# A change to a kernel

A Trainium2 kernel in raw Bass. Each change is traced through the code before it is run; then its result is given, and at the end why.

## The inputs

The reference program's inputs, by name, type and shape:

~~~text
x: float32 [2, 128, 128]
ctx_1024: float32 [2, 2048, 128]
mask_BxSxS2_bk0: bool [2, 128, 2048]
L0_xattn_Wq: float32 [128, 1024]
L0_xattn_Wkv: float32 [128, 2048]
L0_xattn_Wo: float32 [1024, 128]
L0_xattn_bo: float32 [128]
L0_attn_W_DQ: float32 [128, 32]
L0_attn_W_UQ: float32 [32, 128]
L0_attn_W_QR: float32 [32, 64]
L0_attn_W_DKV: float32 [128, 32]
L0_attn_W_UK: float32 [32, 128]
L0_attn_W_UV: float32 [32, 128]
L0_attn_W_KR: float32 [128, 4]
L0_attn_W_O: float32 [128, 128]
L0_ffn_Wr: float32 [128, 8]
L0_ffn_br: float32 [8]
L0_ffn_W1: float32 [8, 128, 512]
L0_ffn_W2: float32 [8, 512, 128]
L1_xattn_Wq: float32 [128, 128]
L1_xattn_Wkv: float32 [256, 128]
L1_xattn_Wo: float32 [128, 128]
L1_xattn_nbias: float32 [1]
L1_attn_W_q: float32 [128, 128]
L1_attn_W_k: float32 [128, 128]
L1_attn_W_v: float32 [128, 128]
L1_attn_b_q: float32 [128]
L1_attn_b_k: float32 [128]
L1_attn_b_v: float32 [128]
L1_ffn_gate_w: float32 [16, 128]
L1_ffn_expert_bias: float32 [16]
L1_ffn_w_gate: float32 [16, 128, 128]
L1_ffn_w_up: float32 [16, 128, 128]
L1_ffn_w_down: float32 [16, 128, 128]
L1_ffn_shared_gate_w: float32 [128, 128]
L1_ffn_shared_up_w: float32 [128, 128]
L1_ffn_shared_down_w: float32 [128, 128]
~~~

## The kernel

This version passes the check below. Parts that the changes do not touch are left out, as marked.

~~~python
from contextlib import ExitStack
import math
import numpy as np
import concourse.bass as bass
from concourse import mybir
F32 = mybir.dt.float32
F32R = mybir.dt.float32r
I32 = mybir.dt.int32
U8 = mybir.dt.uint8
ALU = mybir.AluOpType
ACT = mybir.ActivationFunctionType
AX = mybir.AxisListType
P = 128
B = 2
S = 128
T = B * S
D = 128
CTX = 2048
NBLK = CTX // P
H = 16
DH = 64
QUAD = 4
NQ = B * H // QUAD
CH = CTX // 512
SCALE0 = DH ** -0.5
LAT = 32
DC = D // H
DR = DC // 2
HR = 32
CLIP = 80.0
SCALE_MLA = 1.0 / math.sqrt(DC + DR)
E0 = 8
FF = 512
NF = FF // P
DA = D // H
SCALE1 = 1.0 / math.sqrt(DA)
BIG = 1.0e38
TINY = 1e-32
SCALE_SA = 1.0 / math.sqrt(D)
E1 = 16
TOPK = 8
ROUTE_SCALE = 2.826
EPS = 1e-5
RSQRT_SEED = 0x5F3759DF
WARM = 8
INPUTS = {
# ... lines 47 to 58 left out
    def __init__(self, nc, start, end):
        self.nc, self.at, self.end = nc, start, end
    def take(self, name, shape, dt=F32):
        size = int(np.prod(shape[1:])) * (1 if dt == U8 else 4)
        t = self.nc.alloc_sbuf_tensor_at(name, list(shape), dt, offset=self.at)
        self.at += -(-size // 32) * 32
        assert self.at <= self.end, (name, self.at - self.end)
        return t
def build(nc, ins, out):
    with ExitStack() as ctx:
        def sem(name):
            return ctx.enter_context(nc.semaphore(name))
        def bc(ap, axis, n):
            ap = ap.unsqueeze(axis)
            shape = list(ap.shape)
            shape[axis] = n
            return ap.to_broadcast(shape)
        start = -(-nc.sbuf_base // 32) * 32
        end = nc.sbuf_usable_end
        A = Arena(nc, start, end)
# ... lines 79 to 81 left out
        ident = A.take("ident_sb", (P, P))
# ... lines 83 to 101 left out
        xb = A.take("xb", (P, B, D))
# ... lines 103 to 109 left out
        A = Arena(nc, stage, end)
# ... lines 111 to 124 left out
        A = Arena(nc, probs_at + QUAD * CTX * 4, qk_at)
# ... lines 126 to 131 left out
        A = Arena(nc, stage, probs_at)
        w1 = A.take("w1_sb", (P, E0, FF))
        w2 = A.take("w2_sb", (P, NF, E0, D))
        A = Arena(nc, stage, probs_at)
# ... lines 136 to 140 left out
        A = Arena(nc, probs_at, qk_at)
# ... lines 142 to 145 left out
        qr = A.take("qr", (P, 4, T))
        kr_at = A.at
        kr = A.take("kr", (P, 4, T))
        ropet_at = A.at
        ropet = A.take("ropet", (P, 4, T))
        ropek = A.take("ropek", (P, T))
        vx = A.take("vx", (P, B, H, HR))
        qbd_m = A.take("qbd_m", (P, B, 4, 4, S))
# ... lines 154 to 157 left out
        A = Arena(nc, qr_at, kr_at)
        oTm = A.take("oTm", (P, B, 4, S))
        A = Arena(nc, ropet_at, qk_at)
        attn_m = A.take("attn_m", (P, B, H, DC))
        attn_mT = A.take("attn_mT", (P, T))
        A = Arena(nc, probs_at, qk_at)
        kstack = A.take("kstack", (P, 4, B * CTX), F32R)
        A = Arena(nc, probs_at, qk_at)
# ... lines 166 to 181 left out
        A = Arena(nc, qk_at, ctx_at)
# ... lines 183 to 185 left out
        A = Arena(nc, qk_at, ctx_at)
        xm = A.take("xm", (P, B, E0, S))
        g0 = A.take("g0", (P, NF, T))
        yw = A.take("yw", (P, E0, D))
        A = Arena(nc, qk_at, ctx_at)
        qbd = A.take("qbd", (P, B, 4, 4, S), F32R)
        A = Arena(nc, ctx_at, end)
# ... lines 193 to 195 left out
        A = Arena(nc, ctx_at, end)
# ... lines 197 to 202 left out
        A = Arena(nc, attn0_at, attn0_at + B * H * DH * 4)
        wk_mla = A.take("wk_mla_sb", (P, 5, P))
        A2 = Arena(nc, attn0_at, attn0_at + B * H * DH * 4)
        diag = A2.take("diag", (P, B, E0, S))
        A2 = Arena(nc, attn0_at, attn0_at + B * H * DH * 4)
        q1 = A2.take("q1", (P, 4, T))
        q1s = A2.take("q1s", (P, 4, T), F32R)
        p_first = Arena(nc, attn0_at, stage).take("p_first", (P, 1024))
        A = Arena(nc, attn0_at + B * H * DH * 4, wo0_at)
# ... lines 212 to 216 left out
        ps = ctx.enter_context(nc.psum_tensor("ps", [P, 8, 512], F32))
# ... lines 218 to 233 left out
        kc_read, kr_done, q_terms, qbd_m_dve, qbd_m_pool = (
            sem("kc_read"), sem("kr_done"), sem("q_terms"), sem("qbd_m_dve"), sem("qbd_m_pool"))
# ... lines 236 to 240 left out
        rt_psum, rt_z, rt_e, diag_done = sem("rt_psum"), sem("rt_z"), sem("rt_e"), sem("diag_done")
        xm_psum, xm_act, xm_dve = sem("xm_psum"), sem("xm_act"), sem("xm_dve")
        h0_psum, g0_done, y0_psum = sem("h0_psum"), sem("g0_done"), sem("y0_psum")
        kv_psum, kv_act, k1_split = sem("kv_psum"), sem("kv_act"), sem("k1_split")
        q1s_done, qbd_pool = sem("q1s_done"), sem("qbd_pool")
        cap_big, cap_done = sem("cap_big"), sem("cap_done")
        q1_psum, q1_done, qbd_done = sem("q1_psum"), sem("q1_done"), sem("qbd_done")
# ... lines 248 to 258 left out
        def turn_bank(n):
            return 4 + n % 2 if n < TAIL else (n - TAIL) % 4
        def qk_pair(t, n):
            return t[:, 2 * n:2 * n + 2, :, :].rearrange("p h b s -> p (h b s)")
        def ctx_chunk(i):
            part, c = i // 4, i % 4
            b, nat = part // 2, part % 2
            cols = slice(c * 512, (c + 1) * 512)
            raw = (ctxT_raw0, ctx_raw0)[nat][:, cols] if b == 0 else ctx_raw1[:, nat, cols]
            if nat:
                rows = slice(b * NBLK + 4 * c, b * NBLK + 4 * c + 4)
                hi_t, lo_t = (t[:, rows, :].rearrange("p k d -> p (k d)") for t in (ctx_hi, ctx_lo))
            else:
                hi_t, lo_t = (t[:, b * CTX + c * 512:b * CTX + (c + 1) * 512] for t in (ctxT_hi, ctxT_lo))
            return hi_t, lo_t, raw, load[("ctxT0", "ctx0", "ctxT1", "ctx1")[part]]
        def place_q(engine, j):
            rows = slice(HR * j, HR * j + HR)
            view = "p g (b s) -> p b g s"
            return engine.tensor_tensor(qbd_m[rows, :, :, j, :], qr[rows, :, :].rearrange(view, b=B),
                                        ropet[rows, :, :].rearrange(view, b=B), ALU.add)
        def spread_q(engine, c):
            b, g = c // 4, c % 4
            return engine.tensor_tensor(qbd[:, b, g, :, :], bc(q1s[:, g, b * S:(b + 1) * S], 1, 4),
                                        bc(headsel[:], 2, S), ALU.mult)
        NHS = B * H
        NB0 = NQ * NBLK
        LAG = 3
        TAIL = NB0 - NBLK
        UNITS = NBLK // 2
        COMBOS = B * 4
        NU = COMBOS * UNITS
        NKV = B * CTX // 512
        DOWN_LAG = 4
        FILL = [[("v", i) for i in range(4)],
                [("k", i) for i in range(3)],
                [("k", i) for i in range(3, 7)],
                [("k", 7)] + [("v", i) for i in range(4, NKV)]]
        EP = (E1 + 2) // 2
        def c_of(m):
            return m // UNITS
        def is_first(m):
            return m % UNITS == 0
        def nth(m):
            return m - m // UNITS
        block = ctx.enter_context(nc.Block())
        @block.sync
        def _(sp):
            def get(dst, name, s, src=None):
                sp.dma_start(dst, ins[name] if src is None else src).then_inc(load[s], 16)
            get(x[:], "x_tok", "x")
            get(ident[:], "ident", "x")
            get(wq0[:, 0:2 * P], "wq0", "wqk0", ins["wq0"][:, 0:2 * P])
            get(wk0_t[:, 0:QUAD, :], "wk0_t", "wqk0", ins["wk0_t"][:, 0:QUAD, :])
# ... lines 312 to 338 left out
            sp.wait_ge(mo_proj, 1)
            sp.wait_ge(kv_act, 2 * NKV)
            sp.wait_ge(k1_split, NKV)
            for t in range(4):
                part = k1_lo if t % 2 else k1_hi
                for g in range(4):
                    sp.dma_start(kstack[32 * t:32 * t + 32, g, :].bitcast(F32),
                                 part[32 * g:32 * g + 32, :].bitcast(F32)).then_inc(load["kstack"], 16)
            sp.wait_ge(y0_psum, 2 * B)
            get(wg[:], "wg", "exp1")
            get(wu[:], "wu", "exp1")
# ... lines 350 to 360 left out
        def _(pe):
            mm = nc.tensor.matmul
            def turn_xn(layer):
                pe.wait_ge(xn_ready, layer + 1)
                for b in range(B):
                    last = nc.tensor.transpose(ps[:, 5, b * S:(b + 1) * S], xn[:, b, :], ident[:])
                last.then_inc(xnT_psum, 1)
                pe.wait_ge(xnT_ready, layer + 1)
            def keep_warm(bank, count):
                for _ in range(count):
                    mm(ps[:, bank, 0:T], zeros[:, 0:P], zeros[:], start=True, stop=True)
# ... lines 372 to 375 left out
            def make_q(i):
                pe.wait_ge(load[f"wqk{min(i, 1)}"], 32)
                for t in range(2):
                    last = mm(ps[:, 4, t * T:(t + 1) * T], wq0[:, (2 * i + t) * P:(2 * i + t + 1) * P], xnT[:],
                              start=True, stop=True)
                last.then_inc(q0_psum, 1)
            def make_qk(n):
                pe.wait_ge(q0_sb, n // 2 + 1)
                if n >= 2:
                    pe.wait_ge(qk_lo_done, n - 1)
                for j in range(2):
                    last = mm(ps[:, 6 + n % 2, j * T:(j + 1) * T], wk0_t[:, 2 * n + j, :],
                              q0T[:, n // 2 % 2, n % 2, :], start=True, stop=True)
                last.then_inc(qk_psum, 1)
# ... lines 390 to 432 left out
            def project_v(q):
                pe.wait_ge(u_copied, q + 1)
                if q == 0:
                    pe.wait_ge(load["vo0"], 32)
                for j in range(QUAD):
                    h = (q % QUAD) * QUAD + j // 2 * 2
                    last = mm(ps[:, 6 + q % 2, j * P:(j + 1) * P], u_sb[:, j * S:(j + 1) * S],
                              wv0[:, h * DH:(h + 2) * DH], start=True, stop=True)
                last.then_inc(o_psum, 1)
# ... lines 442 to 479 left out
            made = [0]
            def fill(gap):
                for kind, i in FILL[gap]:
                    n = made[0]
                    if n >= 2:
                        pe.wait_ge(kv_act, n - 1)
                    if kind == "k":
                        last = mm(ps[:, 6 + n % 2, :], wkvo1[:, 0, :], ctxT_raw2[:, i * 512:(i + 1) * 512],
                                  start=True, stop=True)
                    else:
                        for r in range(4):
                            at = (4 * i + r) * P
                            last = mm(ps[:, 6 + n % 2, r * P:(r + 1) * P], ctxT_raw2[:, at:at + P],
                                      wkvo1[:, 1, :], start=True, stop=True)
                    last.then_inc(kv_psum, 1)
                    made[0] += 1
# ... lines 496 to 515 left out
            last.then_inc(vm_psum, 1)
            pe.wait_ge(kc_read, 1)
            for g in range(4):
                last = mm(ps[:, g // 2, (g % 2) * T:(g % 2 + 1) * T], wq_mla[:, 1, g, :], lat_sb[:],
                          start=True, stop=True)
            last.then_inc(qsw_psum, 1)
            fill(1)
            pe.wait_ge(kr_done, 1)
            pe.wait_ge(qbd_m_dve, 1)
            pe.wait_ge(qbd_m_pool, 1)
            for b in range(B):
                for g in range(4):
                    if b and g % 2 == 0:
                        pe.wait_ge(ms_clip, g // 2 + 1)
                    last = mm(ps[:, g, :], kr[:, g, b * S:(b + 1) * S],
                              qbd_m[:, b, g, :, :].rearrange("p j s -> p (j s)"), start=True, stop=True)
                    if g % 2:
                        last.then_inc(ms_psum, 1)
            pe.wait_ge(vm_done, 1)
            for b in range(B):
                for g in range(4):
                    if g % 2 == 0:
                        pe.wait_ge(ms_masked, 2 * b + g // 2 + 1)
                    for j in range(4):
                        last = mm(ps[HR * j:HR * j + HR, 4 + b, g * S:(g + 1) * S], vx[:, b, 4 * g + j, :],
                                  pm[:, b, g, j, :], start=True, stop=True)
                last.then_inc(mo_psum, 1)
            for b in range(B):
# ... lines 544 to 546 left out
                for g in range(4):
                    last = nc.tensor.transpose(ps[:, b, g * P:(g + 1) * P], oTm[:, b, g, :], ident[:])
                last.then_inc(mo_turned, 1)
            for b in range(B):
                pe.wait_ge(mo_norm, b + 1)
                last = nc.tensor.transpose(ps[:, 2, b * S:(b + 1) * S],
                                           attn_m[:, b, :, :].rearrange("p h d -> p (h d)"), ident[:])
            last.then_inc(mo_turned2, 1)
            pe.wait_ge(mo_T2, 1)
            for b in range(B):
                last = mm(ps[:, 3, b * D:(b + 1) * D], attn_mT[:, b * S:(b + 1) * S], wo_mla[:],
                          start=True, stop=True)
            last.then_inc(mo_proj, 1)
            fill(2)
            turn_xn(2)
            for b in range(B):
                last = mm(ps[:, 4, b * E0:(b + 1) * E0], xnT[:, b * S:(b + 1) * S], wr_sb[:],
                          start=True, stop=True)
            last.then_inc(rt_psum, 1)
            fill(3)
            pe.wait_ge(diag_done, 1)
            for b in range(B):
                for eh in range(2):
                    mm(ps[:, 2 * b + eh, :], xn[:, b, :],
                       diag[:, b, 4 * eh:4 * eh + 4, :].rearrange("p e s -> p (e s)"),
                       start=True, stop=True).then_inc(xm_psum, 1)
            pe.wait_ge(load["w1"], 16)
            pe.wait_ge(xm_act, 2)
            pe.wait_ge(xm_dve, 2)
            pe.wait_ge(kv_act, 2 * NKV)
            for f in range(NF):
                for e in range(E0):
                    last = mm(ps[:, 6 + f // 2, (f % 2) * T:(f % 2 + 1) * T], w1[:, e, f * P:(f + 1) * P],
                              xm[:, :, e, :], start=(e == 0), stop=(e == E0 - 1))
                last.then_inc(h0_psum, 1)
            pe.wait_ge(load["w2"], 16)
            pe.wait_ge(g0_done, NF)
            for b in range(B):
                for eh in range(2):
                    for f in range(NF):
                        last = mm(ps[:, 2 * b + eh, :], g0[:, f, b * S:(b + 1) * S],
                                  w2[:, f, 4 * eh:4 * eh + 4, :].rearrange("p e d -> p (e d)"),
                                  start=(f == 0), stop=(f == NF - 1))
                    last.then_inc(y0_psum, 1)
            keep_warm(4, 14)
            turn_xn(3)
# ... lines 593 to 596 left out
            def scores1(m):
# ... lines 598 to 600 left out
                    if is_first(m - 3):
                        pe.wait_ge(relu_done, c_of(m - 3) + 1)
                    else:
                        pe.wait_ge(w1_done, nth(m - 3))
                if m == 0:
                    pe.wait_ge(qbd_done, 1)
                elif u == 0:
                    pe.wait_ge(qbd_pool, c)
                for i in range(2):
                    at = b * CTX + (2 * u + i) * P
                    for a in range(2):
                        dst = ps[:, 2 * (m % 3) + a, :].rearrange("p (h i s) -> p h i s", h=2, i=2)[:, :, i, :]
                        last = mm(dst, kstack[:, g, at:at + P], qbd[:, b, g, 2 * a:2 * a + 2, :],
# ... lines 614 to 687 left out
            def gate_up(i):
                if i >= 2:
                    pe.wait_ge(h1_done, i - 1)
                for w, weights in enumerate((wg, wu)):
                    for r in range(2):
                        e = 2 * i + r
                        if e <= E1:
                            last = mm(ps[:, 2 * (i % 2) + w, r * T:(r + 1) * T], weights[:, e, :], xnT[:],
                                      start=True, stop=True)
                last.then_inc(gu_psum, 1)
            def down(e):
                if e >= 3:
                    pe.wait_ge(y1_added, e - 2)
                pe.wait_ge(h1_done, e // 2 + 1)
                for b in range(B):
                    last = mm(ps[:, (4, 5, 7)[e % 3], b * D:(b + 1) * D], hT1[:, e, b * S:(b + 1) * S],
                              wd[:, e, :], start=True, stop=True)
                last.then_inc(y1_psum, 1)
# ... lines 706 to 713 left out
        def _(act):
            def copy(dst, src):
                return nc.scalar.activation(dst, src, ACT.Copy)
            def copy_xnT(layer):
                act.wait_ge(xnT_psum, layer + 1)
                copy(xnT[:], ps[:, 5, 0:T]).then_inc(xnT_ready, 1)
            def split(i):
                hi_t, _, raw, loaded = ctx_chunk(i)
                act.wait_ge(loaded, 16)
                copy(hi_t, raw).then_inc(splitT_hi, 1)
            def copy_q(i):
                act.wait_ge(q0_psum, i + 1)
                copy(q0T[:, i % 2, :, :].rearrange("p a t -> p (a t)"), ps[:, 4, :]).then_inc(q0_sb, 1)
            def make_qk(i):
                for n in range(2 * i, 2 * i + 2):
                    act.wait_ge(qk_psum, n + 1)
                    copy(qk_pair(qk_hi, n), ps[:, 6 + n % 2, :]).then_inc(qk_hi_done, 1)
# ... lines 731 to 737 left out
            def hi(n):
                act.wait_ge(turned, n + 1)
                if n >= 3:
                    act.wait_ge(pv_done, n - 2)
                copy(pT_hi[:, n % 3, :], ps[:, turn_bank(n), :]).then_inc(hi_done, 1)
            def exp_half(hs, p):
                q, j = hs // QUAD, hs % QUAD
                act.wait_ge(maxed, hs + 1)
                if hs == QUAD and p == 0:
                    act.wait_ge(split_lo, 12)
                if q >= 2 and j == 0 and p == 0:
                    act.wait_ge(turned, NBLK * (q - 1))
                nc.scalar.activation(
                    probs[:, q % 2, j, p * 1024:(p + 1) * 1024].rearrange("p (a n) -> p a n", a=2),
                    ps[:, 2 * p:2 * p + 2, :], ACT.Exp, bias=nmax[:, hs % 2:hs % 2 + 1], scale=SCALE0,
                    accum_out=rowsum[:, hs, p:p + 1]).then_inc(exped, 1)
            def copy_u(q):
                act.wait_ge(pv_done, NBLK * (q + 1))
                if q >= 1:
                    act.wait_ge(o_psum, q)
                copy(u_sb[:], ps[:, 6 + q % 2, :]).then_inc(u_copied, 1)
# ... lines 759 to 781 left out
            made = [0]
            def fill(gap):
                for kind, i in FILL[gap]:
                    n = made[0]
                    act.wait_ge(kv_psum, n + 1)
                    bank = ps[:, 6 + n % 2, :]
                    if kind == "k":
                        cols = slice(i * 512, (i + 1) * 512)
                        copy(k1_raw[:, cols], bank)
                        copy(k1_hi[:, cols], bank).then_inc(kv_act, 1)
                    else:
                        copy(v1[:, 4 * i:4 * i + 4, :, 0:DA],
                             bank.rearrange("p (k h d) -> p k h d", k=4, h=H)).then_inc(kv_act, 1)
                    made[0] += 1
            fill(0)
            copy_xnT(1)
            act.wait_ge(lat_psum, 1)
# ... lines 799 to 801 left out
            copy(vx[:, :, :, 0:DC], ps[:, 5, 0:T].rearrange("p (b h d) -> p b h d", b=B, h=H)).then_inc(vm_done, 1)
            fill(1)
            for i in range(2 * B):
                act.wait_ge(ms_clip, i + 1)
                nc.scalar.activation(pm[:, i // 2, 2 * (i % 2):2 * (i % 2) + 2, :, :].rearrange("p g j s -> p (g j s)"),
                                     clipped[:, i % 2, :], ACT.Exp, scale=SCALE_MLA).then_inc(ms_exp, 1)
            for b in range(B):
                act.wait_ge(mo_psum, b + 1)
                copy(oTm[:, b, :, :].rearrange("p g s -> p (g s)"), ps[:, 4 + b, :]).then_inc(mo_T, 1)
            act.wait_ge(mo_turned2, 1)
            copy(attn_mT[:], ps[:, 2, 0:T]).then_inc(mo_T2, 1)
            fill(2)
            copy_xnT(2)
            act.wait_ge(rt_z, 1)
            nc.scalar.activation(rt[:, 1, :, :], rt[:, 0, :, :], ACT.Exp, scale=-1.0).then_inc(rt_e, 1)
            fill(3)
            for i in range(2):
                act.wait_ge(xm_psum, i + 1)
                copy(xm[:, 0, 4 * i:4 * i + 4, :].rearrange("p e s -> p (e s)"), ps[:, i, :]).then_inc(xm_act, 1)
            for f in range(NF):
                act.wait_ge(h0_psum, 2 * (f // 2) + 2)
                nc.scalar.activation(g0[:, f, :], ps[:, 6 + f // 2, (f % 2) * T:(f % 2 + 1) * T],
                                     ACT.Gelu).then_inc(g0_done, 1)
            copy_xnT(3)
            act.wait_ge(q1_psum, 1)
            nc.scalar.activation(q1[:].rearrange("p (a g) t -> p a (g t)", a=2), ps[:, 0:2, :], ACT.Copy,
                                 scale=SCALE1).then_inc(q1_done, 1)
            def copy_o1(c):
                act.wait_ge(pv1_done, UNITS * (c + 1))
                copy(oT1[:, c, :], ps[:, 6 + c % 2, 0:S]).then_inc(o1_copied, 1)
            def relu_first(c):
                m = c * UNITS
                act.wait_ge(s1_psum, m + 1)
                if c:
                    act.wait_ge(sq_pool, c)
                at = 2 * (m % 3)
                nc.scalar.activation(w_first[:].rearrange("p (a n) -> p a n", a=2), ps[:, at:at + 2, :], ACT.Relu,
                                     bias=nbias[:]).then_inc(relu_done, 1)
            def weighed_at(at):
                return (at - 1) // (UNITS - 1) * UNITS + (at - 1) % (UNITS - 1) + 1
            for m in range(NU):
                if m % UNITS == 3 and m >= UNITS:
# ... lines 844 to 872 left out
            act.wait_ge(gt_z, 1)
            nc.scalar.activation(sc1[:, 1, :, :], sc1[:, 0, :, :], ACT.Exp, scale=-1.0).then_inc(gt_e, 1)
            for i in range(EP):
                n = T * (2 if 2 * i + 1 <= E1 else 1)
# ... lines 877 to 879 left out
                nc.scalar.activation(silu_g[:, i % 2, 0:n], ps[:, 2 * (i % 2), 0:n], ACT.Silu)\
                    .then_inc(silu_done, 1)
        @block.gpsimd
        def _(pool):
            nc.gpsimd.memset(zeros[:], 0.0).then_inc(warm, 1)
            for i in range(4, 16):
                hi_t, lo_t, raw, _ = ctx_chunk(i)
                pool.wait_ge(split_hi, i - 3)
                nc.gpsimd.tensor_tensor(lo_t, raw, hi_t, ALU.subtract).then_inc(split_lo, 1)
            pool.wait_ge(load["small"], 16 * N_SMALL)
            nc.gpsimd.tensor_tensor(xb[:], x[:], bc(bias_rows[:, 0:D], 1, B), ALU.add).then_inc(xb_done, 1)
            nc.gpsimd.tensor_scalar(neg_nbias[:], nbias[:], -1.0, None, ALU.mult).then_inc(zeroed, 1)
            pool.wait_ge(proj0, 1)
            nc.gpsimd.memset(vx[:, :, :, DC:DC + 1], 1.0)
            nc.gpsimd.memset(vx[:, :, :, DC + 1:HR], 0.0).then_inc(zeroed, 1)
            nc.gpsimd.memset(qbd_m[:], 0.0).then_inc(zeroed, 1)
            nc.gpsimd.memset(v1[:, :, :, DA:DA + 1], 1.0).then_inc(zeroed, 1)
            pool.wait_ge(q_terms, 1)
            pool.wait_ge(zeroed, 4)
            place_q(nc.gpsimd, 3).then_inc(qbd_m_pool, 1)
            pool.wait_ge(qbd_m_pool, 1)
            for i in range(2 * B):
                pool.wait_ge(ms_exp, i + 1)
                part = pm[:, i // 2, 2 * (i % 2):2 * (i % 2) + 2, :, :].rearrange("p g j s -> p (g j) s")
                nc.gpsimd.affine_select(out=part, in_=part, compare_op=ALU.is_ge, fill=0.0, base=0,
                                        pattern=[[0, 8], [1, S]], channel_multiplier=-1).then_inc(ms_masked, 1)
            items = [item for gap in FILL for item in gap]
            for n, (kind, i) in enumerate(items):
                if kind == "k":
                    cols = slice(i * 512, (i + 1) * 512)
                    pool.wait_ge(kv_act, n + 1)
                    nc.gpsimd.tensor_tensor(k1_lo[:, cols], k1_raw[:, cols], k1_hi[:, cols],
                                            ALU.subtract).then_inc(k1_split, 1)
            pool.wait_ge(q1s_done, 1)
            pool.wait_ge(keep_done, 1)
            for c in range(COMBOS):
                if c + 1 < COMBOS:
                    spread_q(nc.gpsimd, c + 1).then_inc(qbd_pool, 1)
                pool.wait_ge(relu_done, c + 1)
                heads = w_first[:].rearrange("p (h n) -> p h n", h=4)
                nc.gpsimd.tensor_tensor(heads, heads, bc(keep[:, c // 4, :], 1, 4), ALU.mult).then_inc(kept, 1)
                pool.wait_ge(kept, c + 1)
                if c:
                    pool.wait_ge(pv1_done, UNITS * c)
                nc.gpsimd.tensor_tensor(p_first[:], w_first[:], w_first[:], ALU.mult).then_inc(sq_pool, 1)
        @block.vector
        def _(dve):
            v = nc.vector
            links = [0]
            def link(ins_):
                links[0] += 1
                ins_.then_inc(chain, 1)
                dve.wait_ge(chain, links[0])
            def layer_norm(layer):
                for b in range(B):
                    s = v.bn_stats(stats[:, b, :], x[:, b, :])
                link(s)
                for b in range(B):
                    s = v.bn_aggr(mv[:, b, :], stats[:, b, :])
                link(s)
                var, y, t, half = (nwt[:, i, :] for i in range(4))
                v.tensor_scalar(half, mv[:, :, 1], EPS, -0.5, ALU.add, ALU.mult)
                link(v.tensor_scalar(var, mv[:, :, 1], EPS, None, ALU.add))
                link(v.tensor_scalar(seed[:, 0, :], var.bitcast(I32), 1, None, ALU.logical_shift_right))
                link(v.tensor_scalar(y.bitcast(I32), seed[:, 0, :], -1.0, float(RSQRT_SEED), ALU.mult, ALU.add))
                for _ in range(3):
                    for b in range(B):
                        s = v.scalar_tensor_tensor(t[:, b:b + 1], y[:, b:b + 1], half[:, b:b + 1],
                                                   y[:, b:b + 1], ALU.mult, ALU.mult)
                    link(s)
                    link(v.scalar_tensor_tensor(y, t, 1.5, y, ALU.add, ALU.mult))
                for b in range(B):
                    s = v.tensor_scalar(xn[:, b, :], x[:, b, :], mv[:, b, 0:1], nwt[:, 1, b:b + 1],
                                        ALU.subtract, ALU.mult)
                s.then_inc(xn_ready, 1)
            dve.wait_ge(load["x"], 32)
            layer_norm(0)
            def qk_rest(n):
                dve.wait_ge(qk_hi_done, n + 1)
                v.tensor_tensor(qk_pair(qk_lo, n), ps[:, 6 + n % 2, :], qk_pair(qk_hi, n),
                                ALU.subtract).then_inc(qk_lo_done, 1)
            def split_rest(i):
                hi_t, lo_t, raw, _ = ctx_chunk(i)
                dve.wait_ge(splitT_hi, i + 1)
                v.tensor_tensor(lo_t, raw, hi_t, ALU.subtract).then_inc(splitT_lo, 1)
            def split(i):
                hi_t, _, raw, loaded = ctx_chunk(i)
                dve.wait_ge(loaded, 16)
                v.tensor_copy(hi_t, raw).then_inc(split_hi, 1)
# ... lines 969 to 974 left out
            def lo(n):
                dve.wait_ge(hi_done, n + 1)
                v.tensor_tensor(pT_lo[:, n % 3, :], ps[:, turn_bank(n), :], pT_hi[:, n % 3, :],
                                ALU.subtract).then_inc(lo_done, 1)
            def half_max(hs, p):
                dve.wait_ge(scored, 2 * hs + p + 1)
                return v.tensor_reduce(max2[:, p:p + 1], ps[:, 2 * p:2 * p + 2, :], AX.XY, ALU.max)
# ... lines 982 to 995 left out
            for step in range(NHS + QUAD):
# ... lines 997 to 1007 left out
                if step < NHS:
                    link(half_max(step, 1))
                    v.tensor_scalar(nmax[:, step % 2:step % 2 + 1], max2[:, 0:1], max2[:, 1:2], -SCALE0,
                                    ALU.max, ALU.mult).then_inc(maxed, 1)
                if 2 <= step < 4:
                    qk_rest(2 * step - 1)
# ... lines 1014 to 1028 left out
            link(v.tensor_tensor(x[:].rearrange("p b d -> p (b d)"), ps[:, 4, 0:T],
                                 xb[:].rearrange("p b d -> p (b d)"), ALU.add))
            layer_norm(1)
            cos, sin = rope[:, 0, :], rope[:, 1, :]
            rows_gb = "p g (b s) -> p (g b) s"
            def banks(a):
                return ps[:, a:a + 2, :].rearrange("p a (g s) -> p (a g) s", s=S)
            dve.wait_ge(k_psum, 1)
            v.tensor_tensor(ropek[:].rearrange("p (b s) -> p b s", b=B),
                            ps[:, 4, 0:T].rearrange("p (b s) -> p b s", b=B), bc(sin, 1, B), ALU.mult)
            v.tensor_tensor(kr[:].rearrange(rows_gb, b=B), banks(0), bc(cos, 1, 8), ALU.mult).then_inc(kc_read, 1)
            dve.wait_ge(kc_read, 1)
            v.tensor_tensor(kr[:], kr[:], bc(ropek[:], 1, 4), ALU.add).then_inc(kr_done, 1)
            dve.wait_ge(q_psum, 1)
            v.tensor_tensor(qr[:].rearrange(rows_gb, b=B), banks(2), bc(cos, 1, 8), ALU.mult)
            dve.wait_ge(qsw_psum, 1)
            v.tensor_tensor(ropet[:].rearrange(rows_gb, b=B), banks(0), bc(sin, 1, 8), ALU.mult)\
                .then_inc(q_terms, 1)
            dve.wait_ge(q_terms, 1)
            dve.wait_ge(zeroed, 3)
            for j in range(3):
                s = place_q(v, j)
            s.then_inc(qbd_m_dve, 1)
            for i in range(2 * B):
                dve.wait_ge(ms_psum, i + 1)
                if i >= 2:
                    dve.wait_ge(ms_exp, i - 1)
                at = 2 * (i % 2)
                v.tensor_scalar(clipped[:, i % 2, :].rearrange("p (a n) -> p a n", a=2), ps[:, at:at + 2, :],
                                CLIP, -CLIP, ALU.min, ALU.max).then_inc(ms_clip, 1)
            for b in range(B):
                dve.wait_ge(mo_turned, b + 1)
                heads = ps[:, b, :].rearrange("p (h d) -> p h d", d=HR)
                link(v.reciprocal(rl_m[:, b, :], heads[:, :, DC]))
                v.tensor_tensor(attn_m[:, b, :, :], heads[:, :, 0:DC], bc(rl_m[:, b, :], 2, DC), ALU.mult)\
                    .then_inc(mo_norm, 1)
            dve.wait_ge(mo_proj, 1)
            xf = x[:].rearrange("p b d -> p (b d)")
            link(v.tensor_tensor(xf, ps[:, 3, 0:T], xf, ALU.add))
            layer_norm(2)
            z, ez, r, eq, onehot = (rt[:, i, :, :] for i in range(5))
            dve.wait_ge(rt_psum, 1)
            v.tensor_tensor(z, ps[:, 4, 0:B * E0].rearrange("p (b e) -> p b e", b=B),
                            bc(br_sb[:], 1, B), ALU.add).then_inc(rt_z, 1)
            dve.wait_ge(rt_e, 1)
            link(v.tensor_scalar(ez, ez, 1.0, None, ALU.add))
            link(v.reciprocal(r, ez))
            link(v.tensor_reduce(rtm[:, 0, :], r, AX.X, ALU.max))
            link(v.tensor_tensor(eq, r, bc(rtm[:, 0, :], 2, E0), ALU.is_equal))
            link(v.tensor_tensor(eq, eq, bc(rank_sb[:], 1, B), ALU.mult))
            link(v.tensor_reduce(rtm[:, 1, :], eq, AX.X, ALU.max))
            link(v.tensor_tensor(onehot, eq, bc(rtm[:, 1, :], 2, E0), ALU.is_equal))
            for b in range(B):
                s = v.tensor_tensor(diag[:, b, :, :], bc(ident[:], 1, E0), bc(onehot[:, b, :], 2, S), ALU.mult)
            s.then_inc(diag_done, 1)
            link(v.tensor_tensor(eq, onehot, bc(rtm[:, 0, :], 2, E0), ALU.mult))
            for i in range(2):
                dve.wait_ge(xm_psum, 3 + i)
                v.tensor_copy(xm[:, 1, 4 * i:4 * i + 4, :].rearrange("p e s -> p (e s)"), ps[:, 2 + i, :])\
                    .then_inc(xm_dve, 1)
            dve.wait_ge(load["mask"], 16)
            dve.wait_ge(zeroed, 1)
            dve.wait_ge(k1_split, NKV)
            v.tensor_scalar(cap[:], mask_sb[:], 0.0, BIG, ALU.is_equal, ALU.mult).then_inc(cap_big, 1)
            dve.wait_ge(cap_big, 1)
            v.tensor_scalar(cap[:], cap[:], neg_nbias[:], None, ALU.add).then_inc(cap_done, 1)
            for b in range(B):
                dve.wait_ge(y0_psum, 2 * b + 2)
                link(v.tensor_tensor(yw[:], ps[:, 2 * b:2 * b + 2, :].rearrange("p a (e d) -> p (a e) d", d=D),
                                     bc(eq[:, b, :], 2, D), ALU.mult))
                link(v.tensor_reduce(xb[:, b, :], yw[:].rearrange("p e d -> p d e"), AX.X, ALU.add))
            link(v.tensor_tensor(x[:], x[:], xb[:], ALU.add))
            layer_norm(3)
            v.memset(ps[:, 6:8, :], 0.0).then_inc(acc_zero, 1)
            dve.wait_ge(cap_done, 1)
            v.tensor_scalar(keep[:], cap[:].rearrange("p (b k) s -> p b (k s)", b=B)[:, :, 0:2 * S], neg_nbias[:],
                            None, ALU.is_gt).then_inc(keep_done, 1)
            dve.wait_ge(q1_done, 1)
            link(v.tensor_copy(q1s[:], q1[:]))
            v.tensor_tensor(q1s[64:128], q1[64:128], q1s[64:128], ALU.subtract).then_inc(q1s_done, 1)
            dve.wait_ge(q1s_done, 1)
            spread_q(v, 0).then_inc(qbd_done, 1)
            dve.wait_ge(load["kstack"], 256)
            for m in range(NU):
                if is_first(m):
                    continue
                c, u, at = m // UNITS, m % UNITS, nth(m)
                dve.wait_ge(s1_psum, m + 1)
# ... lines 1117 to 1120 left out
                v.scalar_tensor_tensor(
                    w_ring[:, (at - 1) % 3, :].rearrange("p (h n) -> p h n", h=4),
                    ps[:, bank:bank + 2, :].rearrange("p a (h n) -> p (a h) n", h=2), neg_nbias[:],
                    bc(cap[:, k:k + 2, :].rearrange("p i s -> p (i s)"), 1, 4), ALU.max, ALU.min)\
                    .then_inc(w1_done, 1)
            dve.wait_ge(o1_turned, 1)
            for b in range(B):
                o4 = ps[:, b, :].rearrange("p (h d) -> p h d", d=HR)
                r4 = rl1[:, 4 * b:4 * b + 4, :].rearrange("p g j -> p (g j)")
                link(v.tensor_scalar(r4, o4[:, :, DA], TINY, None, ALU.add))
                link(v.reciprocal(r4, r4))
                s = v.tensor_tensor(attn1[:, b, :, :], o4[:, :, 0:DA], bc(r4, 2, DA), ALU.mult)
# ... lines 1133 to 1137 left out
            v.tensor_tensor(v_sa[:], ps[:, 1, 0:T].rearrange("p (b d) -> p b d", b=B),
                            bc(bias_rows[:, D:2 * D], 1, B), ALU.add).then_inc(sa_v, 1)
            dve.wait_ge(sa_score, 1)
            link(v.tensor_reduce(mx_sa[:, 0, :], ps[:, 2, 0:T].rearrange("p (b s) -> p b s", b=B), AX.X, ALU.max))
            v.tensor_scalar(mx_sa[:, 1, :], mx_sa[:, 0, :], -SCALE_SA, None, ALU.mult).then_inc(sa_max, 1)
            dve.wait_ge(sa_exp, B)
            link(v.reciprocal(mx_sa[:, 3, :], mx_sa[:, 2, :]))
# ... lines 1145 to 1154 left out
            def gated(i):
                n = T * (2 if 2 * i + 1 <= E1 else 1)
                dve.wait_ge(silu_done, i + 1)
                v.tensor_tensor(hT1[:, 2 * i:2 * i + n // T, :].rearrange("p e t -> p (e t)"),
                                ps[:, 2 * (i % 2) + 1, 0:n], silu_g[:, i % 2, 0:n], ALU.mult).then_inc(h1_done, 1)
            def count_better(b):
                ge, gt = cmp1[:, 0, b, :, :], cmp1[:, 1, b, :, :]
                mine, other = bc(sel[:, b, :], 2, E1), bc(sel[:, b, :], 1, E1)
                v.tensor_tensor(gt, other, mine, ALU.is_gt)
                link(v.tensor_tensor(ge, other, mine, ALU.is_ge))
                link(v.tensor_tensor(ge, ge, below[:], ALU.mult))
                link(v.tensor_tensor(gt, gt, ge, ALU.max))
                link(v.tensor_reduce(comb[:, b, :], gt, AX.X, ALU.add))
            def add_expert(e):
                dve.wait_ge(y1_psum, e + 1)
                for b in range(B):
                    y = ps[:, (4, 5, 7)[e % 3], b * D:(b + 1) * D]
                    if e == E1:
                        s = v.tensor_tensor(x[:, b, :], y, x[:, b, :], ALU.add)
                    else:
                        s = v.scalar_tensor_tensor(x[:, b, :], y, comb[:, b, e:e + 1], x[:, b, :],
                                                   ALU.mult, ALU.add)
                s.then_inc(y1_added, 1)
                dve.wait_ge(y1_added, e + 1)
# ... lines 1179 to 1201 left out
N_SMALL = 11
def _rope_tables():
    inv = np.float32(10000.0) ** (-np.arange(0, DR, 2, dtype=np.float32) / np.float32(DR))
    ang = np.arange(S, dtype=np.float32)[:, None] * inv
    table = np.zeros((4, HR, 2, S), np.float32)
    table[:, :DC, 0] = 1.0
    for r in range(DR):
        table[:, DC + r, 0] = np.cos(ang[:, r // 2])
        table[:, DC + r, 1] = np.sin(ang[:, r // 2]) * (-1.0 if r % 2 == 0 else 1.0)
    return table.reshape(P, 2, S)
# ... lines 1212 to 1223 left out
    qr = a["L0_attn_W_QR"].reshape(LAT, 4, 4, DR)
# ... lines 1225 to 1237 left out
    rows = lambda v, n: np.broadcast_to(v[None, :], (P, n))
# ... lines 1239 to 1268 left out
def kernel(**inputs):
# ... lines 1270 to 1275 left out
    for name, shape in INPUTS.items():
        a = arrays[name]
        assert a.shape == shape, (name, a.shape, shape)
        ins[name] = nc.dram_tensor(f"in_{name}", shape, mybir.dt.from_np(a.dtype), kind="ExternalInput").ap()
    out = nc.dram_tensor("out_x", (B, S, D), F32, kind="ExternalOutput").ap()
# ... lines 1281 to 1284 left out
~~~

## The check

Each version is built for the chip and then run in the instruction-level simulator with its race detector on. The run must end, and the outputs must be finite and agree with the reference within bounds. A version can fail by a data race, a semaphore race, a deadlock, NaN or inf, wrong values, a read of memory that it has not written, or a refusal by the build. The simulator fills memory that was never written with NaN and refuses most reads of bytes that still belong to an earlier tile.

## Change 1, to the kernel above

~~~diff
--- before.py
+++ after.py
@@ -271,11 +271,9 @@
             else:
                 hi_t, lo_t = (t[:, b * CTX + c * 512:b * CTX + (c + 1) * 512] for t in (ctxT_hi, ctxT_lo))
             return hi_t, lo_t, raw, load[("ctxT0", "ctx0", "ctxT1", "ctx1")[part]]
-        def place_q(engine, j):
-            rows = slice(HR * j, HR * j + HR)
-            view = "p g (b s) -> p b g s"
-            return engine.tensor_tensor(qbd_m[rows, :, :, j, :], qr[rows, :, :].rearrange(view, b=B),
-                                        ropet[rows, :, :].rearrange(view, b=B), ALU.add)
+        def place_q(engine, b, j):
+            rows, cols = slice(HR * j, HR * j + HR), slice(b * S, (b + 1) * S)
+            return engine.tensor_tensor(qbd_m[rows, b, :, j, :], qr[rows, :, cols], ropet[rows, :, cols], ALU.add)
         def spread_q(engine, c):
             b, g = c // 4, c % 4
             return engine.tensor_tensor(qbd[:, b, g, :, :], bc(q1s[:, g, b * S:(b + 1) * S], 1, 4),
@@ -289,10 +287,11 @@
         NU = COMBOS * UNITS
         NKV = B * CTX // 512
         DOWN_LAG = 4
-        FILL = [[("v", i) for i in range(4)],
-                [("k", i) for i in range(3)],
+        FILL = [[("v", i) for i in range(5)],
+                [("k", i) for i in range(2)],
+                [("k", 2)],
                 [("k", i) for i in range(3, 7)],
-                [("k", 7)] + [("v", i) for i in range(4, NKV)]]
+                [("k", 7)] + [("v", i) for i in range(5, NKV)]]
         EP = (E1 + 2) // 2
         def c_of(m):
             return m // UNITS
@@ -521,9 +520,9 @@
             last.then_inc(qsw_psum, 1)
             fill(1)
             pe.wait_ge(kr_done, 1)
-            pe.wait_ge(qbd_m_dve, 1)
-            pe.wait_ge(qbd_m_pool, 1)
-            for b in range(B):
+            for b in range(B):
+                pe.wait_ge(qbd_m_dve, b + 1)
+                pe.wait_ge(qbd_m_pool, b + 1)
                 for g in range(4):
                     if b and g % 2 == 0:
                         pe.wait_ge(ms_clip, g // 2 + 1)
@@ -531,6 +530,7 @@
                               qbd_m[:, b, g, :, :].rearrange("p j s -> p (j s)"), start=True, stop=True)
                     if g % 2:
                         last.then_inc(ms_psum, 1)
+            fill(2)
             pe.wait_ge(vm_done, 1)
             for b in range(B):
                 for g in range(4):
@@ -557,15 +557,15 @@
                 last = mm(ps[:, 3, b * D:(b + 1) * D], attn_mT[:, b * S:(b + 1) * S], wo_mla[:],
                           start=True, stop=True)
             last.then_inc(mo_proj, 1)
-            fill(2)
+            fill(3)
             turn_xn(2)
             for b in range(B):
                 last = mm(ps[:, 4, b * E0:(b + 1) * E0], xnT[:, b * S:(b + 1) * S], wr_sb[:],
                           start=True, stop=True)
             last.then_inc(rt_psum, 1)
-            fill(3)
-            pe.wait_ge(diag_done, 1)
-            for b in range(B):
+            fill(4)
+            for b in range(B):
+                pe.wait_ge(diag_done, b + 1)
                 for eh in range(2):
                     mm(ps[:, 2 * b + eh, :], xn[:, b, :],
                        diag[:, b, 4 * eh:4 * eh + 4, :].rearrange("p e s -> p (e s)"),
@@ -604,6 +604,7 @@
                         pe.wait_ge(w1_done, nth(m - 3))
                 if m == 0:
                     pe.wait_ge(qbd_done, 1)
+                    pe.wait_ge(q1_done, 2)
                 elif u == 0:
                     pe.wait_ge(qbd_pool, c)
                 for i in range(2):
@@ -805,16 +806,17 @@
                 act.wait_ge(ms_clip, i + 1)
                 nc.scalar.activation(pm[:, i // 2, 2 * (i % 2):2 * (i % 2) + 2, :, :].rearrange("p g j s -> p (g j s)"),
                                      clipped[:, i % 2, :], ACT.Exp, scale=SCALE_MLA).then_inc(ms_exp, 1)
+            fill(2)
             for b in range(B):
                 act.wait_ge(mo_psum, b + 1)
                 copy(oTm[:, b, :, :].rearrange("p g s -> p (g s)"), ps[:, 4 + b, :]).then_inc(mo_T, 1)
             act.wait_ge(mo_turned2, 1)
             copy(attn_mT[:], ps[:, 2, 0:T]).then_inc(mo_T2, 1)
-            fill(2)
+            fill(3)
             copy_xnT(2)
             act.wait_ge(rt_z, 1)
             nc.scalar.activation(rt[:, 1, :, :], rt[:, 0, :, :], ACT.Exp, scale=-1.0).then_inc(rt_e, 1)
-            fill(3)
+            fill(4)
             for i in range(2):
                 act.wait_ge(xm_psum, i + 1)
                 copy(xm[:, 0, 4 * i:4 * i + 4, :].rearrange("p e s -> p (e s)"), ps[:, i, :]).then_inc(xm_act, 1)
@@ -824,8 +826,9 @@
                                      ACT.Gelu).then_inc(g0_done, 1)
             copy_xnT(3)
             act.wait_ge(q1_psum, 1)
-            nc.scalar.activation(q1[:].rearrange("p (a g) t -> p a (g t)", a=2), ps[:, 0:2, :], ACT.Copy,
-                                 scale=SCALE1).then_inc(q1_done, 1)
+            for i in range(2):
+                nc.scalar.activation(q1[:, 2 * i:2 * i + 2, :].rearrange("p g t -> p (g t)"), ps[:, i, :],
+                                     ACT.Copy, scale=SCALE1).then_inc(q1_done, 1)
             def copy_o1(c):
                 act.wait_ge(pv1_done, UNITS * (c + 1))
                 copy(oT1[:, c, :], ps[:, 6 + c % 2, 0:S]).then_inc(o1_copied, 1)
@@ -894,10 +897,14 @@
             nc.gpsimd.memset(vx[:, :, :, DC + 1:HR], 0.0).then_inc(zeroed, 1)
             nc.gpsimd.memset(qbd_m[:], 0.0).then_inc(zeroed, 1)
             nc.gpsimd.memset(v1[:, :, :, DA:DA + 1], 1.0).then_inc(zeroed, 1)
+            pool.wait_ge(kc_read, 1)
+            nc.gpsimd.tensor_tensor(kr[:], kr[:], bc(ropek[:], 1, 4), ALU.add).then_inc(kr_done, 1)
+            pool.wait_ge(kr_done, 1)
             pool.wait_ge(q_terms, 1)
             pool.wait_ge(zeroed, 4)
-            place_q(nc.gpsimd, 3).then_inc(qbd_m_pool, 1)
-            pool.wait_ge(qbd_m_pool, 1)
+            for b in range(B):
+                place_q(nc.gpsimd, b, 3).then_inc(qbd_m_pool, 1)
+                pool.wait_ge(qbd_m_pool, b + 1)
             for i in range(2 * B):
                 pool.wait_ge(ms_exp, i + 1)
                 part = pm[:, i // 2, 2 * (i % 2):2 * (i % 2) + 2, :, :].rearrange("p g j s -> p (g j) s")
@@ -910,7 +917,7 @@
                     pool.wait_ge(kv_act, n + 1)
                     nc.gpsimd.tensor_tensor(k1_lo[:, cols], k1_raw[:, cols], k1_hi[:, cols],
                                             ALU.subtract).then_inc(k1_split, 1)
-            pool.wait_ge(q1s_done, 1)
+            pool.wait_ge(q1s_done, 2)
             pool.wait_ge(keep_done, 1)
             for c in range(COMBOS):
                 if c + 1 < COMBOS:
@@ -1037,8 +1044,6 @@
             v.tensor_tensor(ropek[:].rearrange("p (b s) -> p b s", b=B),
                             ps[:, 4, 0:T].rearrange("p (b s) -> p b s", b=B), bc(sin, 1, B), ALU.mult)
             v.tensor_tensor(kr[:].rearrange(rows_gb, b=B), banks(0), bc(cos, 1, 8), ALU.mult).then_inc(kc_read, 1)
-            dve.wait_ge(kc_read, 1)
-            v.tensor_tensor(kr[:], kr[:], bc(ropek[:], 1, 4), ALU.add).then_inc(kr_done, 1)
             dve.wait_ge(q_psum, 1)
             v.tensor_tensor(qr[:].rearrange(rows_gb, b=B), banks(2), bc(cos, 1, 8), ALU.mult)
             dve.wait_ge(qsw_psum, 1)
@@ -1046,9 +1051,10 @@
                 .then_inc(q_terms, 1)
             dve.wait_ge(q_terms, 1)
             dve.wait_ge(zeroed, 3)
-            for j in range(3):
-                s = place_q(v, j)
-            s.then_inc(qbd_m_dve, 1)
+            for b in range(B):
+                for j in range(3):
+                    s = place_q(v, b, j)
+                s.then_inc(qbd_m_dve, 1)
             for i in range(2 * B):
                 dve.wait_ge(ms_psum, i + 1)
                 if i >= 2:
@@ -1079,8 +1085,8 @@
             link(v.tensor_reduce(rtm[:, 1, :], eq, AX.X, ALU.max))
             link(v.tensor_tensor(onehot, eq, bc(rtm[:, 1, :], 2, E0), ALU.is_equal))
             for b in range(B):
-                s = v.tensor_tensor(diag[:, b, :, :], bc(ident[:], 1, E0), bc(onehot[:, b, :], 2, S), ALU.mult)
-            s.then_inc(diag_done, 1)
+                v.tensor_tensor(diag[:, b, :, :], bc(ident[:], 1, E0), bc(onehot[:, b, :], 2, S), ALU.mult)\
+                    .then_inc(diag_done, 1)
             link(v.tensor_tensor(eq, onehot, bc(rtm[:, 0, :], 2, E0), ALU.mult))
             for i in range(2):
                 dve.wait_ge(xm_psum, 3 + i)
@@ -1093,21 +1099,26 @@
             dve.wait_ge(cap_big, 1)
             v.tensor_scalar(cap[:], cap[:], neg_nbias[:], None, ALU.add).then_inc(cap_done, 1)
             for b in range(B):
-                dve.wait_ge(y0_psum, 2 * b + 2)
-                link(v.tensor_tensor(yw[:], ps[:, 2 * b:2 * b + 2, :].rearrange("p a (e d) -> p (a e) d", d=D),
-                                     bc(eq[:, b, :], 2, D), ALU.mult))
-                link(v.tensor_reduce(xb[:, b, :], yw[:].rearrange("p e d -> p d e"), AX.X, ALU.add))
-            link(v.tensor_tensor(x[:], x[:], xb[:], ALU.add))
+                for eh in range(2):
+                    dve.wait_ge(y0_psum, 2 * b + eh + 1)
+                    part = yw[:, 4 * eh:4 * eh + 4, :]
+                    link(v.tensor_tensor(part, ps[:, 2 * b + eh, :].rearrange("p (e d) -> p e d", d=D),
+                                         bc(eq[:, b, 4 * eh:4 * eh + 4], 2, D), ALU.mult))
+                    link(v.tensor_reduce(xb[:, b, :], part.rearrange("p e d -> p d e"), AX.X, ALU.add))
+                    link(v.tensor_tensor(x[:, b, :], x[:, b, :], xb[:, b, :], ALU.add))
             layer_norm(3)
             v.memset(ps[:, 6:8, :], 0.0).then_inc(acc_zero, 1)
             dve.wait_ge(cap_done, 1)
             v.tensor_scalar(keep[:], cap[:].rearrange("p (b k) s -> p b (k s)", b=B)[:, :, 0:2 * S], neg_nbias[:],
                             None, ALU.is_gt).then_inc(keep_done, 1)
-            dve.wait_ge(q1_done, 1)
-            link(v.tensor_copy(q1s[:], q1[:]))
-            v.tensor_tensor(q1s[64:128], q1[64:128], q1s[64:128], ALU.subtract).then_inc(q1s_done, 1)
-            dve.wait_ge(q1s_done, 1)
-            spread_q(v, 0).then_inc(qbd_done, 1)
+            for part, ready in ((slice(0, 1), 1), (slice(1, 4), 2)):
+                dve.wait_ge(q1_done, ready)
+                link(v.tensor_copy(q1s[:, part, :], q1[:, part, :]))
+                v.tensor_tensor(q1s[64:128, part, :], q1[64:128, part, :], q1s[64:128, part, :],
+                                ALU.subtract).then_inc(q1s_done, 1)
+                dve.wait_ge(q1s_done, ready)
+                if ready == 1:
+                    spread_q(v, 0).then_inc(qbd_done, 1)
             dve.wait_ge(load["kstack"], 256)
             for m in range(NU):
                 if is_first(m):
~~~

### Trace

1. Hunks in order.
 - `place_q` takes `b`: `qbd_m`, `qr`, `ropet` sliced by batch.
 - `FILL` becomes five lists: `v4` moves forward into gap 0, `k2` into a new gap; banks 6 and 7, `kv_psum`, `kv_act`.
 - PE MLA scores: waits on `qbd_m_dve` and `qbd_m_pool` per batch.
 - PE `fill(2)` after the scores; later gaps renumbered; `diag_done` waited per batch.
 - `scores1`: extra wait `q1_done` 2.
 - ACT: the matching fills; the `q1` copy is split into two, banks 0 and 1.
 - Pool: takes the `kr` addition and `kr_done`; `place_q` per batch; `q1s_done` 2.
 - DVE: `kr` addition removed; `place_q`, `diag`, expert combine and `q1s` split up.

2. `place_q` shapes. `qbd_m[rows, b, :, j, :]` is [32,4,128]; `qr[rows, :, cols]` and `ropet[rows, :, cols]` are the same, all starting at partition 32j. Both inputs begin in one quadrant, so the cross-quadrant hang the Trainium skill describes under VectorE does not arise. For j=3 Pool works on SBUF only.

3. `FILL` count. NKV = 2·2048/512 = 8. Lists hold 5, 2, 1, 4, 4 = 16 items, v0 to v7 and k0 to k7 once each. Pool flattens the same lists, so `kv_act, n + 1` matches: k0 is n=5, k2 is n=7, k7 is n=12.

4. Is bank reuse guarded in the fills? Item n goes to bank 6 + n%2 and waits `kv_act` at n-1, so item n-2 has been copied. n=4 waits 3 inside gap 0; ACT's `fill(0)` runs all five. n=7 in the new gap waits 6. n=15 waits 14. `kv_act` is incremented once per item, after both copies of a k item. The MLA work around the new gap uses banks 0 to 5, and the `w1` matmuls into 6 and 7 wait `kv_act, 2 * NKV`.

5. Deadlock around the new `fill(2)`? ACT order: `fill(1)`, four exponentials, `fill(2)`, `oTm` copies. PE order: `fill(1)`, scores for b=0 and 1, `fill(2)`, weighted sums. Scores at b=1, g=0 wait `ms_clip` 1; at g=2 they wait 2. DVE clips i=0,1 without waiting on ACT; i=2 waits `ms_exp` 1, i=3 waits 2. All four `ms_psum` precede PE's `fill(2)`, so ACT reaches its own `fill(2)`, which needs `kv_psum` 8 from that PE gap. The weighted sums then wait `vm_done`, already given, and `ms_masked`, which Pool makes from `ms_exp`. No cycle exists.

6. Is the data of `v4` ready in gap 0? It reads `ctxT_raw2` columns 2048 to 2559 and writes `v1[:, 16:20, :, 0:DA]`. Old gap 0 stopped at column 2047; old gap 2 read to 3583. The load and wait of `ctxT_raw2` are in lines left out, so a split load cannot be excluded; no printed line shows one. On the write side, Pool's memset already touches every row of `v1` after `proj0`, disjoint from columns 0:DA. The exact previous owner of rows 16 to 19 is also in lines left out. This is the residual risk. `k2` only moves later, and k3 onward keep their place.

7. The `kr` addition on Pool. DVE writes `ropek`, then `kr` with `.then_inc(kc_read, 1)`; Pool waits `kc_read` 1. VectorE's queue is strict FIFO by the Trainium skill's PSUM page, and the increment sits on the later instruction, so both writes are covered. Pool adds in SBUF, element by element in place, on its own partitions, with shapes [P,4,T] and a broadcast [P,T]. PE waits `kr_done` 1 before reading `kr`. `kc_read` needs nothing that Pool issues after this wait, so Pool's wait cannot form a cycle.

8. Waits removed with the DVE block: `dve.wait_ge(kc_read, 1)` guarded only the addition. `qr` is written from banks 2 and 3 after `q_psum`, `ropet` from banks 0 and 1 after `qsw_psum`; PE still waits `kc_read` before overwriting banks 0 and 1. Can anything overwrite `ropek` while Pool reads it? `attn_m` and `attn_mT` take 2048 of `ropet`'s 4096 bytes and stop short of it; `kstack` waits for `mo_proj`, which follows `kr_done` through PE.

9. Per-batch scores. DVE issues j=0,1,2 for b=0 and increments on the last, then b=1. Pool reaches 1, then 2. PE at b=0 reads `qbd_m[:, 0]` while b=1 is being written: separate bytes. Zeroing is still ordered by `zeroed` 3 on DVE and 4 on Pool. PE's first scores overwrite banks 0 to 3; DVE's reads of them ended at `q_terms`, which DVE waits before placing. `oTm` over `qr` comes after both batches' placements, since scores b=1 wait 2 and 2.

10. `diag` split. `onehot` is linked first. Each batch increments once, and PE waits 1 then 2, reading only that half. Banks 0 to 3 were released: bank 3 was read by the linked residual addition before `layer_norm(2)`. ACT copies xm 1 and 2, DVE 3 and 4, unchanged.

11. Expert combine. Trips wait `y0_psum` 1, 2, 3, 4; PE increments in (b, eh) order on bank 2b+eh. The PSUM operand is [P,4,128], `eq[:, b, 4*eh:4*eh+4]` broadcasts to [P,4,128], and there is only one PSUM input. Each of the three instructions is linked, so `xb[:, b, :]` is consumed before its rewrite at eh=1. The two halves sum to the old value, as one expert is nonzero. PE writes the next bank while DVE reads this one: different banks. The last wait is still 4, so `layer_norm(3)` and the memset of banks 6 and 7 keep their order behind the GELU reads.

12. `q1` split. ACT writes `q1[:, 0:2]` from bank 0, then `q1[:, 2:4]` from bank 1. DVE's slice 0:1 needs only the first; 1:4 waits 2. `spread_q(v, 0)` is b=0, g=0, reading `q1s[:, 0]`, finished by `q1s_done` 1.

13. Does earlier `qbd_done` uncover anything? Formerly it implied all of `q1` was read. PE overwriting banks 0 and 1 at m=0 is now held by `q1_done` 2. `p_first` occupies `q1`'s 4096 bytes, but Pool writes it after `q1s_done` 2. ACT's `relu_first` writes `w_first` while DVE may still read `q1`: its address is in lines left out, but `w_first` lives together with `p_first` (over `q1`) and with `q1s`, which Pool still reads for c=1, so it can lie over neither. `w_ring` is written by DVE after its second `q1s_done` wait. Pool's `spread_q` for c≥1 uses slices covered by 2.

14. Weighing. Every changed count and bank closes on a printed line. The riskiest new access is `v4` in gap 0, whose bank reuse closes on `pe.wait_ge(kv_act, n - 1)` but whose load wait is unseen. The next riskiest, the early start of scores, closes on `pe.wait_ge(q1_done, 2)` and `pool.wait_ge(q1s_done, 2)`. The forecast is a pass.

Verdict before the run: it passes the check (chance of passing: 86 in 100).

### Result

The version passed the check.

## Why change 1 passed

A near version failed with a data race:

~~~text
PsumBankConflict: PSUM bank conflict (core 0): PE WRITE(ps) and the earlier Activation READ(ps) both use PSUM bank 1, partitions 0-31, and nothing orders them: the earlier instruction is Activation instruction #263 and engine PE is only synchronized with Activation instructions through #262.
Prior Instruction I-4021 : ACT Activation out=[dt.float32@q1_150_set+512:[[1024, 128], [1, 512]]] in=[dt.float32@ps_set+512:[[4096, 128], [1, 512]], 0, 0.35355339059327373, 0] func=ActivationFunctionType.Copy  update:S[q1_done]++1
[cut]
~~~

From that version to this one:

~~~diff
--- before.py
+++ after.py
@@ -605,4 +605,5 @@
                 if m == 0:
                     pe.wait_ge(qbd_done, 1)
+                    pe.wait_ge(q1_done, 2)
                 elif u == 0:
                     pe.wait_ge(qbd_pool, c)
~~~

The easiest place to break was the split of the `q1` copy. The old single copy read banks 0 and 1 together. DVE waited for it before `spread_q(v, 0).then_inc(qbd_done, 1)`, so `qbd_done` alone told PE that both banks were free.

Now the i=1 copy reads `ps[:, 1, :]` under its own `q1_done` increment. DVE spreads as soon as `ready == 1`, so `qbd_done` covers only the first copy. At m=0 `scores1` writes `ps[:, 2 * (m % 3) + a, :]`, which is banks 0 and 1. `pe.wait_ge(q1_done, 2)` supplies the missing order.

The near version differs by that one line, and its message fits. Prior instruction I-4021 reads `ps` from element 512, bank 1, with `q1_done` as its update. PE is synchronized with Activation only through #262, likely the first copy reached through `qbd_done`. The PE instruction's own id is cut, so naming it the m=0 score matmul is likely. The rule comes from the message and agrees with the Trainium skill's PSUM page: two engines on one bank and quadrant must be ordered.

The other early readers hold too: `pool.wait_ge(q1s_done, 2)` covers the later slices and `p_first` over `q1`.

The trace in hindsight. Step 13 decided it: `qbd_done` no longer covers the whole copy, and `q1_done` 2 holds banks 0 and 1, exactly the line whose absence failed. Step 6 rested on left-out lines for the load wait of `ctxT_raw2` and the earlier owner of `v1` rows 16 to 19; the pass settles that doubt for the checker. Step 13 also inferred the place of `w_first` from what lives beside it, since its address is left out; no conflict was reported. The counts hold on recount: 5+2+1+4+4 = 16 items, and `attn_m` plus `attn_mT` take 2048 of 4096 bytes. Behaviour on a chip: not run.

To carry over. When one PSUM read is split so that a consumer can start after the first part, check whether the semaphore that freed the banks still follows the last part; if not, the next writer of a bank it no longer covers must be ordered behind that bank's read, here by its own wait on the full count.
